# A change to a kernel

A Trainium2 kernel in Tile for eight cores. Each change is traced through the code before it is run; then its result is given, and at the end why.

## The inputs

From the reference program:

~~~python
kernel_name = 'mk_decoder_preln_d1_seqx_r4_2f26c4'
~~~

The reference program's inputs, by name, type and shape, before any split over the cores:

~~~text
x: bfloat16 [1, 2048, 256]
ctx_1024: bfloat16 [1, 1601, 256]
L0_attn_W_qkv: bfloat16 [256, 768]
L0_attn_b_qkv: bfloat16 [768]
L0_attn_ln_w: bfloat16 [256]
L0_attn_ln_b: bfloat16 [256]
L0_xattn_Wq: bfloat16 [256, 256]
L0_xattn_bq: bfloat16 [256]
L0_xattn_Wk: bfloat16 [256, 256]
L0_xattn_bk: bfloat16 [256]
L0_xattn_Wv: bfloat16 [256, 256]
L0_xattn_bv: bfloat16 [256]
L0_xattn_Wo: bfloat16 [256, 256]
L0_xattn_bo: bfloat16 [256]
L0_ffn_Wq: bfloat16 [256, 256]
L0_ffn_bq: bfloat16 [256]
L0_ffn_Wk: bfloat16 [256, 256]
L0_ffn_bk: bfloat16 [256]
L0_ffn_Wv: bfloat16 [256, 256]
L0_ffn_bv: bfloat16 [256]
L0_ffn_Wo: bfloat16 [256, 256]
L0_ffn_bo: bfloat16 [256]
L0_ffn_router_w: bfloat16 [256, 1]
L0_ffn_router_b: bfloat16 [1]
L0_ffn_W1: bfloat16 [4, 256, 1024]
L0_ffn_b1: bfloat16 [4, 1024]
L0_ffn_W2: bfloat16 [4, 1024, 256]
L0_ffn_b2: bfloat16 [4, 256]
L0_ffn_ln1_g: bfloat16 [256]
L0_ffn_ln1_b: bfloat16 [256]
L0_ffn_ln2_g: bfloat16 [256]
L0_ffn_ln2_b: bfloat16 [256]
~~~

## The kernel

This version passes the check below.

~~~python
from contextlib import ExitStack
import ml_dtypes
import numpy as np
import concourse.bass as bass
from concourse import mybir
from concourse.expressions import smin
BF = mybir.dt.bfloat16
F32 = mybir.dt.float32
I32 = mybir.dt.int32
A = mybir.AluOpType
AX = mybir.AxisListType
AF = mybir.ActivationFunctionType
ET = mybir.EngineType
GROUP = [list(range(8))]
EPS = 1e-5
KV = 4 * 128 + 16 * 17
def input_shard_spec():
    return {}
class Background:
    HOLD = -1
    def __init__(self):
        self.tasks = []
        self.now = 0
        self.held = None
    def add(self, gen, first=False):
        self.tasks.insert(0 if first else len(self.tasks), [gen, self.now])
    def one(self, force=False):
        for t in [self.held] if self.held else list(self.tasks):
            while force or t[1] <= self.now:
                try:
                    d = next(t[0])
                except StopIteration:
                    self.tasks.remove(t)
                    break
                self.held = t if d == self.HOLD else None
                t[1] = self.now + max(d or 0, 0)
                return True
        return False
    def tick(self):
        self.now += 1
    def drain(self):
        while self.tasks:
            if not self.one():
                self.tick()
class CountPE:
    def __init__(self, eng):
        self.eng = eng
        self.cols = [0]
        self.ns = [0]
    def matmul(self, out, lhsT, rhs, **kw):
        n = int(np.prod(rhs.shape[1:]))
        self.cols[0] += n * lhsT.shape[0] // 128
        self.ns[0] += n / 1.95 + (0 if lhsT.shape[0] == 128 else 150)
        return self.eng.matmul(out, lhsT, rhs, **kw)
    def transpose(self, out, in_, ident):
        self.ns[0] += 66
        return self.eng.transpose(out, in_, ident)
def kernel(tc, ins, outs):
    nc = tc.nc
    out = outs[0][:, :, :]
    w = {k: v[tuple(slice(None) for _ in v.shape)] for k, v in ins.items()}
    V, S, G, T = nc.vector, nc.scalar, nc.gpsimd, CountPE(nc.tensor)
    def const_bf(name, arr):
        return nc.inline_tensor(np.ascontiguousarray(arr.astype(ml_dtypes.bfloat16)), name=name)
    ident_d = const_bf("c_ident", np.eye(128, dtype=np.float32))
    pp, cc_ = np.arange(128)[:, None], np.arange(192)[None]
    mB = ((cc_ - pp >= 0) & (cc_ - pp < 64)) / 128.0
    mask_d = const_bf("c_mask", mB)
    mA = np.zeros((8, 64, 64))
    mA[1:] = ((np.arange(64)[None] - np.arange(64)[:, None] + 64) < 64) / 128.0
    maskh_d = const_bf("c_maskh", mA.reshape(512, 64))
    okrow = np.ones((8, 128), np.float32)
    okrow[4, :63] = 0
    okrow_d = nc.inline_tensor(okrow, name="c_okrow")
    with ExitStack() as es:
        cst = es.enter_context(tc.sbuf_pool(name="cst", bufs=1))
        wk = es.enter_context(tc.sbuf_pool(name="wk", bufs=2))
        tmp = es.enter_context(tc.sbuf_pool(name="tmp", bufs=4))
        ptp = es.enter_context(tc.sbuf_pool(name="ptp", bufs=4))
        def C(name, shape, dt=BF):
            return cst.tile(shape, dt, name=name)
        prelude = ExitStack()
        prelude.enter_context(tc.manual_schedule(engines={ET.PE, ET.Activation, ET.DVE, ET.Pool}))
        pre = prelude.enter_context(tc.psum_pool(name="pre", bufs=8))
        def early(shape=(128, 512), dt=F32):
            return pre.tile(list(shape), dt, name="p")
        def big():
            return pss.tile([128, 3, 512], F32, name="s")
        def misc(shape=(128, 512), dt=F32):
            return (post[0].tile(list(shape), dt, name="p") if post else psm.tile(list(shape), dt, name="m"))
        post = []
        pid = nc.sync.partition_id()
        zz = C("zz", [128, 512])
        V.memset(zz[:], 0.0)
        ident = C("ident", [128, 128])
        nc.scalar.dma_start(out=ident[:], in_=ident_d[:])
        Wqkv = C("Wqkv", [128, 2, 768])
        nc.scalar.dma_start(out=Wqkv[:, 0], in_=w["L0_attn_W_qkv"][0:128, :])
        S.preload_act_table(AF.Exp)
        xo = C("xo", [128, 2, 256])
        xh = C("xh", [64, 256])
        nc.sync.dma_start(out=xo[:], in_=w["x"][0, bass.ds(pid * 256, 256), :].rearrange("(t p) c -> p t c", p=128))
        nc.sync.dma_start(out=Wqkv[:, 1], in_=w["L0_attn_W_qkv"][128:256, :])
        nc.sync.dma_start(out=xh[:], in_=w["x"][0, bass.ds((pid * 256 + 1984) % 2048, 64), :])
        ctx = C("ctx", [128, 2, 256])
        nc.sync.dma_start(out=ctx[:, 0], in_=w["ctx_1024"][0, bass.ds(pid * 128, 128), :])
        nc.sync.dma_start(out=ctx[:, 1], in_=w["ctx_1024"][0, bass.ds(smin(pid * 128 + 1024, 1473), 128), :])
        Wx = C("Wx", [128, 4, 2, 256])
        def loadw(eng, dst, n):
            eng.dma_start(out=dst, in_=w[n].rearrange("(c p) o -> p c o", p=128))
        loadw(nc.scalar, Wx[:, 1], "L0_xattn_Wk")
        loadw(nc.scalar, Wx[:, 2], "L0_xattn_Wv")
        waug = C("waug", [2, 768])
        nc.sync.dma_start(out=waug[1:2], in_=w["L0_attn_b_qkv"].rearrange("(o c) -> o c", o=1))
        maskh = C("maskh", [64, 64])
        nc.sync.dma_start(out=maskh[:], in_=maskh_d[bass.ds(pid * 64, 64), :])
        okv = C("okv", [128, 1], F32)
        nc.sync.dma_start(out=okv[:], in_=okrow_d[bass.ds(pid, 1), :].rearrange("o p -> p o"))
        brow = C("brow", [16, 128])
        frow = C("frow", [64, 128])
        V.memset(brow[:], 0.0)
        for i, n in enumerate(["L0_xattn_bq", "L0_xattn_bk", "L0_ffn_bq", "L0_ffn_bk"]):
            nc.gpsimd.dma_start(
                out=brow[4 * i : 4 * i + 4].rearrange("g (j d) -> g j d", d=32)[:, :, 0:16],
                in_=w[n].rearrange("(g j d) -> g j d", j=4, d=16),
            )
        mask = C("mask", [128, 192])
        nc.sync.dma_start(out=mask[:], in_=mask_d[:])
        loadw(nc.sync, Wx[:, 0], "L0_xattn_Wq")
        nc.sync.dma_start(out=frow[0:32], in_=w["L0_ffn_b1"].rearrange("e (f p) -> (e f) p", p=128))
        nc.sync.dma_start(out=frow[32:34], in_=w["L0_xattn_bv"].rearrange("(c p) -> c p", p=128))
        nc.sync.dma_start(out=frow[34:36], in_=w["L0_ffn_bv"].rearrange("(c p) -> c p", p=128))
        bc = {}
        def load_bc(eng, n):
            bc[n] = C("bc_" + n, [128, 256])
            eng.dma_start(out=bc[n][:], in_=w[n].partition_broadcast(128))
        load_bc(nc.sync, "L0_attn_ln_b")
        load_bc(nc.sync, "L0_attn_ln_w")
        loadw(nc.sync, Wx[:, 3], "L0_xattn_Wo")
        Wf = C("Wf", [128, 4, 2, 256])
        for i, n in enumerate(["Wq", "Wk", "Wv", "Wo"]):
            loadw(nc.sync, Wf[:, i], "L0_ffn_" + n)
        bo = C("bo", [1, 2, 256])
        nc.sync.dma_start(out=bo[:, 0], in_=w["L0_xattn_bo"].rearrange("(o c) -> o c", o=1))
        nc.sync.dma_start(out=bo[:, 1], in_=w["L0_ffn_bo"].rearrange("(o c) -> o c", o=1))
        b2 = C("b2", [1, 4, 256])
        cb = C("cb", [128, 4, 256])
        V.memset(cb[:], 0.0)
        for n in ["L0_ffn_ln1_g", "L0_ffn_ln1_b", "L0_ffn_ln2_g", "L0_ffn_ln2_b"]:
            load_bc(nc.sync, n)
        rw = C("rw", [128, 256])
        nc.sync.dma_start(out=rw[:], in_=w["L0_ffn_router_w"].rearrange("c o -> (c o)").partition_broadcast(128))
        rb = C("rb", [128, 1])
        nc.sync.dma_start(out=rb[:], in_=w["L0_ffn_router_b"].partition_broadcast(128))
        nc.sync.dma_start(out=b2[:], in_=w["L0_ffn_b2"].rearrange("(o e) c -> o e c", o=1))
        W1 = C("W1", [128, 4, 2, 1024])
        W2 = C("W2", [128, 4, 8, 256])
        onesc = C("onesc", [128, 1])
        V.memset(onesc[:], 1.0)
        mhalf = C("mhalf", [128, 4], F32)
        G.memset(mhalf[:], -0.5)
        phalf = C("phalf", [128, 4], F32)
        G.memset(phalf[:], 0.5)
        wxq = C("wxq", [128, 2, 512])
        wxk = C("wxk", [128, 2, 512])
        wfq = C("wfq", [128, 2, 512])
        wfk = C("wfk", [128, 2, 512])
        V.memset(wxq[:], 0.0)
        V.memset(wxk[:], 0.0)
        kvx = C("kvx", [128, 16, KV])
        kvf = C("kvf", [128, 16, KV])
        mine = C("mine", [128, 4, KV])
        for i in (0, 2, 3):
            V.memset(mine[:, i, 512:KV].rearrange("p (h d) -> p h d", d=17)[:, :, 16:17], 1.0)
        ones2 = C("ones2", [128, 128])
        ob = C("ob", [128, 2, 256])
        QZ = C("QZ", [128, 2, 4, 4, 128])
        for t_ in (wfq, wfk, ob, ones2):
            V.memset(t_[:], 0.0)
        V.memset(ones2[0:1], 1.0)
        V.memset(ones2[32:33], 1.0)
        def powr(dst, src, n, half):
            G.tensor_tensor(dst, src, half[0 : dst.shape[0], 0:n], A.pow)
        def stats(xin, nm, extra_var=None):
            st = wk.tile([128, 6], F32, name="st" + nm)
            V.bn_stats(st[:], xin)
            mv = wk.tile([128, 2], F32, name="mv" + nm)
            V.bn_aggr(mv[:], st[:])
            ve = wk.tile([128, 1], F32, name="ve" + nm)
            if extra_var is None:
                V.tensor_scalar_add(ve[:], mv[:, 1:2], EPS)
            else:
                V.scalar_tensor_tensor(ve[:], extra_var, EPS, mv[:, 1:2], A.mult, A.add)
            rs = wk.tile([128, 1], F32, name="rs" + nm)
            powr(rs[:], ve[:], 1, mhalf)
            return mv[:, 0:1], rs[:]
        def layernorm(xin, dst, nm):
            m, r = stats(xin, nm)
            V.tensor_scalar(dst, xin, m, r, A.subtract, A.mult)
        def affine_ln(xin, dst, nm, gamma, resid, extra_var=None):
            m, r = stats(xin, nm, extra_var)
            d_ = tmp.tile([128, 256], F32, name="aln", tag="tmp")
            V.scalar_tensor_tensor(d_[:], xin, m, gamma, A.subtract, A.mult)
            V.scalar_tensor_tensor(dst, d_[:], r, resid, A.mult, A.add)
        def transpose2(src, dst, copy=None, alloc=misc):
            p = alloc((128, 2, 128), BF)
            for c in range(2):
                T.transpose(p[:, c], src[:, c * 128 : c * 128 + 128], ident[:])
            (copy or V.tensor_copy)(dst, p[:])
        spare = early()
        collective = ExitStack()
        first_kv = collective.enter_context(tc.collective(replica_groups=GROUP, shared_outs=[kvx[:]], sems=2))
        def send_kv(i):
            first_kv.remote_dma_broadcast_einops(kvx[:, 8 * i : 8 * i + 8], mine[:, i], remote_sem=first_kv.sems[i], repeat="R p f -> S p R f")
        def keep_warm(n):
            for _ in range(n):
                T.matmul(spare[:, 0:256], zz[:, 0:128], zz[:, 0:256], start=True, stop=True)
        keep_warm(17)
        xT = C("xT", [128, 2, 320])
        ptA = [early((128, 192), BF) for _ in range(2)]
        for c in range(2):
            cs = slice(c * 128, c * 128 + 128)
            T.transpose(ptA[c][:, 64:192], xo[:, 0, cs], ident[:])
            T.transpose(ptA[c][:, 0:64], xh[:, cs], ident[0:64, 0:64])
        for c in range(2):
            S.copy(xT[:, c, 0:192], ptA[c][:])
        for a, b in ((0, 512), (512, 768)):
            pcs = early()
            for c in range(2):
                T.matmul(pcs[0:1, 0 : b - a], onesc[:], Wqkv[:, c, a:b], start=c == 0, stop=c == 1)
            S.mul(waug[0:1, a:b], pcs[0:1, 0 : b - a], -1.0)
        ptB = early((128, 2, 128), BF)
        for c in range(2):
            T.transpose(ptB[:, c], xo[:, 1, c * 128 : c * 128 + 128], ident[:])
        S.copy(xT[:, :, 192:320], ptB[:])
        mv0 = C("mv0", [128, 3, 2], F32)
        V.memset(mv0[:, 0], 1.0)
        st0 = C("st0", [128, 3, 6], F32)
        ve0 = C("ve0", [128, 3], F32)
        sd0 = C("sd0", [128, 3], F32)
        rv0 = C("rv0", [128, 3], F32)
        ms = C("ms", [128, 3, 2])
        aug = C("aug", [2, 320])
        def row_std(a, b):
            V.tensor_scalar_add(ve0[:, a:b], mv0[:, a:b, 1], EPS)
            powr(sd0[:, a:b], ve0[:, a:b], b - a, phalf)
        def row_cols(a, b):
            V.tensor_copy(ms[:, a:b, 0], mv0[:, a:b, 0])
            V.reciprocal(rv0[:, a:b], ve0[:, a:b])
            V.tensor_copy(ms[:, a:b, 1], sd0[:, a:b])
        V.bn_stats(st0[:, 1], xo[:, 0])
        V.bn_stats(st0[0:64, 0], xh[:])
        V.bn_aggr(mv0[:, 1], st0[:, 1])
        V.bn_aggr(mv0[0:64, 0], st0[0:64, 0])
        row_std(0, 2)
        V.bn_stats(st0[:, 2], xo[:, 1])
        V.bn_aggr(mv0[:, 2], st0[:, 2])
        row_cols(0, 2)
        row_std(2, 3)
        woT = C("woT", [128, 2, 256])
        wvT = C("wvT", [128, 2, 256])
        def transpose_w(i, dst, pad, alloc=early, copy=None):
            p = alloc((128, 2, 256), BF)
            for ic in range(2):
                for oc in range(2):
                    T.transpose(p[:, ic, oc * 128 : oc * 128 + 128], Wx[:, i, oc, ic * 128 : ic * 128 + 128], ident[:])
            if pad:
                (copy or S.copy)(dst[:].rearrange("p c (h d) -> p c h d", d=32)[:, :, :, 0:16], p[:].rearrange("p c (h d) -> p c h d", d=16))
            else:
                (copy or S.copy)(dst[:], p[:])
        def k_fill(i, srcT, wk_, bcols, alloc, on_act):
            p = alloc()
            for g in range(4):
                for c in range(2):
                    T.matmul(p[:, g * 128 : g * 128 + 128], wk_[:, c, g * 128 : g * 128 + 128], srcT[:, c], start=c == 0, stop=c == 1)
            if on_act:
                for g in range(4):
                    gs = slice(g * 128, g * 128 + 128)
                    S.activation(mine[:, i, gs], p[:, gs], AF.Identity, bias=bcol[:, bcols + g : bcols + g + 1])
            else:
                dst = mine[:, i, 0:512].rearrange("p (g q) -> p g q", g=4)
                V.tensor_tensor(dst, p[:].rearrange("p (g q) -> p g q", g=4), bcast(bcols), A.add)
        def v_fill(i, srcT, wv_, alloc, on_act, ok=None):
            p = alloc()
            for c in range(2):
                T.matmul(p[:, 0:256], srcT[:, c], wv_[:, c], start=c == 0, stop=c == 1)
            dst = mine[:, i, 512:KV].rearrange("p (h d) -> p h d", d=17)[:, :, 0:16]
            p3 = p[:, 0:256].rearrange("p (h d) -> p h d", d=16)
            if ok is not None:
                S.activation(dst, p3, AF.Copy, scale=ok)
            elif on_act:
                S.copy(dst, p3)
            else:
                V.tensor_copy(dst, p3)
        def bcast(bcols):
            return bcol[:, bcols : bcols + 4].rearrange("p (g o) -> p g o", o=1).to_broadcast([128, 4, 128])
        stg = wk.tile([128, 1920], F32, name="stg", tag="x8")
        qT = stg[:, 0:512].rearrange("p (c t q) -> p c t q", c=2, t=2)
        kT = stg[:, 512:1152].rearrange("p (c q) -> p c q", c=2)
        v0 = stg[:, 1152:1920].rearrange("p (t c) -> p t c", t=3)
        sT = C("sT", [128, 2, 192], F32)
        TOK = ((0, 64), (64, 192), (192, 320))
        def proj_mm(dst, wof, a, b, step, first, last):
            n = b - a
            for o in range(2):
                ws = slice(wof + o * 128, wof + o * 128 + 128)
                l, r = (Wqkv[:, step, ws], xT[:, step, a:b]) if step < 2 else (waug[:, ws], aug[:, a:b])
                T.matmul(dst[:, o * n : o * n + n], l, r, start=first and o == 0, stop=last, skip_group_check=True)
        def v_mm(dst, t, steps):
            a, b = TOK[t]
            for c in steps:
                l, r = (xT[:, c, a:b], Wqkv[:, c, 512:768]) if c < 2 else (aug[:, a:b], waug[:, 512:768])
                T.matmul(dst[0 : b - a, 0:256], l, r, start=c == 0, stop=c == 2, skip_group_check=True)
        def two(p, n):
            return p[:, 0 : 2 * n].rearrange("p (o q) -> p o q", o=2)
        pqa, pka = early(), early()
        for c in range(2):
            proj_mm(pqa, 0, 64, 192, c, c == 0, False)
            proj_mm(pka, 256, 0, 192, c, c == 0, False)
        pva = [early(), early()]
        v_mm(pva[1], 1, (0, 1))
        paug = early()
        for t in (1, 0):
            n = TOK[t][1] - TOK[t][0]
            T.matmul(paug[0:2, slice(*TOK[t])], ms[0:n, t], ident[0:n, 0:n], start=True, stop=True)
        S.copy(aug[:, 0:192], paug[0:2, 0:192])
        v_mm(pva[0], 0, (0, 1))
        transpose_w(1, wxk, True)
        pb = early((128, 16), BF)
        T.transpose(pb[:], brow[:], ident[0:16, 0:16])
        bcol = C("bcol", [128, 16], F32)
        S.copy(bcol[:], pb[:])
        proj_mm(pqa, 0, 64, 192, 2, False, True)
        proj_mm(pka, 256, 0, 192, 2, False, True)
        V.tensor_copy(qT[:, :, 0], two(pqa, 128))
        S.copy(kT[:, :, 0:192], two(pka, 192))
        v_mm(pva[1], 1, (2,))
        v_mm(pva[0], 0, (2,))
        V.tensor_scalar(v0[:, 1], pva[1][:, 0:256], rv0[:, 1:2], None, A.mult)
        V.tensor_scalar(v0[0:64, 0], pva[0][0:64, 0:256], rv0[0:64, 0:1], None, A.mult)
        row_cols(2, 3)
        pc = early((128, 2, 256), BF)
        for c in range(2):
            for t in range(2):
                T.transpose(pc[:, t, c * 128 : c * 128 + 128], ctx[:, t, c * 128 : c * 128 + 128], ident[:])
        cT = C("cT", [128, 2, 2, 128])
        S.copy(cT[:].rearrange("p t c q -> p t (c q)"), pc[:])
        transpose_w(2, wvT, False)
        paug = early()
        T.matmul(paug[0:2, 0:128], ms[:, 2], ident[:], start=True, stop=True)
        S.copy(aug[:, 192:320], paug[0:2, 0:128])
        psc = early()
        for c in range(2):
            T.matmul(psc[:, 0:128], kT[:, c, 64:192], qT[:, c, 0], start=c == 0, stop=c == 1)
        for c in range(2):
            T.matmul(psc[0:64, 128:192], kT[:, c, 0:64], qT[:, c, 0, 0:64], start=c == 0, stop=c == 1)
        V.tensor_tensor(sT[:, 0, 0:128], psc[:, 0:128], mask[:, 0:128], A.mult)
        V.tensor_tensor(sT[0:64, 0, 128:192], psc[0:64, 128:192], maskh[:], A.mult)
        k_fill(0, cT[:, 0], wxk, 4, early, True)
        v_fill(0, cT[:, 0], wvT, early, True)
        po = early()[:, 0:256]
        T.matmul(po, sT[:, 0, 0:128], v0[:, 1], start=True, stop=False, skip_group_check=True)
        T.matmul(po[0:64], sT[0:64, 0, 128:192], v0[0:64, 0], start=False, stop=True, skip_group_check=True)
        pqb, pkb, pvb = early(), early(), early()
        for c in range(3):
            proj_mm(pqb, 0, 192, 320, c, c == 0, c == 2)
            proj_mm(pkb, 256, 192, 320, c, c == 0, c == 2)
        v_mm(pvb, 2, (0, 1, 2))
        S.copy(qT[:, :, 1], two(pqb, 128))
        S.copy(kT[:, :, 192:320], two(pkb, 128))
        S.activation(v0[:, 2], pvb[:, 0:256], AF.Copy, scale=rv0[:, 2:3])
        S.copy(mine[:, 1, 512:KV].rearrange("p (h d) -> p h d", d=17)[:, :, 16], okv[:].to_broadcast([128, 16]))
        k_fill(1, cT[:, 1], wxk, 4, early, True)
        v_fill(1, cT[:, 1], wvT, early, True, okv[:])
        waits = []
        def exchange(*pairs):
            with tc.collective(replica_groups=GROUP, shared_outs=[d for d, _ in pairs], sems=len(pairs)) as cc:
                for i, (dst, m_) in enumerate(pairs):
                    cc.remote_dma_broadcast_einops(dst, m_, remote_sem=cc.sems[i], repeat="R p f -> S p R f")
                    waits.append(lambda i=i, dst=dst, cc=cc: cc.wait_inc(cc.sems[i], 16, acquire=[dst]))
        def arrive():
            while waits:
                waits.pop(0)()
        transpose_w(0, wxq, True)
        xb = C("xb", [128, 2, 256], F32)
        for t in range(2):
            G.tensor_tensor(xb[:, t], xo[:, t], bc["L0_attn_ln_b"][:], A.add)
        send_kv(0)
        x1 = C("x1", [128, 2, 256], F32)
        hT = C("hT", [128, 2, 2, 128])
        QTx = C("QTx", [128, 4, 256])
        QTf = C("QTf", [128, 4, 256])
        def q_fill(src, wq, bcols, dst, t, alloc=misc):
            split = alloc is early
            parts = ((2, 3), (0, 1)) if split else ((0, 1, 2, 3),)
            for gs in parts:
                p = alloc()
                for i, g in enumerate(gs):
                    for c in range(2):
                        T.matmul(p[:, i * 128 : i * 128 + 128], wq[:, c, g * 128 : g * 128 + 128], src[:, c], start=c == 0, stop=c == 1)
                if split and gs[0] == 2:
                    for i, g in enumerate(gs):
                        S.activation(dst[:, g, t * 128 : t * 128 + 128], p[:, i * 128 : i * 128 + 128], AF.Identity, bias=bcol[:, bcols + g : bcols + g + 1])
                else:
                    n = len(gs)
                    bias = bcol[:, bcols : bcols + n].rearrange("p (g o) -> p g o", o=1).to_broadcast([128, n, 128])
                    V.tensor_tensor(dst[:, 0:n, t * 128 : t * 128 + 128], p[:, 0 : n * 128].rearrange("p (g q) -> p g q", g=n), bias, A.add)
        affine_ln(po, x1[:, 0], "o", bc["L0_attn_ln_w"][:], xb[:, 0], extra_var=ve0[:, 1:2])
        h0 = wk.tile([128, 256], BF, name="h")
        layernorm(x1[:, 0], h0[:], "1")
        send_kv(1)
        psb = early()
        for c in range(2):
            T.matmul(psb[:, 0:128], kT[:, c, 192:320], qT[:, c, 1], start=c == 0, stop=c == 1)
        for c in range(2):
            T.matmul(psb[:, 128:192], kT[:, c, 64:192], qT[:, c, 1, 0:64], start=c == 0, stop=c == 1)
        keep_warm(6)
        transpose2(h0, hT[:, 0], V.tensor_copy, early)
        keep_warm(1)
        q_fill(hT[:, 0], wxq, 0, QTx, 0, early)
        V.tensor_tensor(sT[:, 1], psb[:, 0:192], mask[:], A.mult)
        V.memset(QZ[:, 0].rearrange("p b c d -> p (b c d)"), 0.0)
        keep_warm(3)
        for i in range(2):
            first_kv.wait_inc(first_kv.sems[i], 16, acquire=[kvx[:, 8 * i : 8 * i + 8]])
        collective.close()
        for c in range(2):
            G.tensor_copy(wfk[:, c].rearrange("p (h d) -> p h d", d=32)[:, :, 0:16], Wf[:, 1, c].rearrange("p (h d) -> p h d", d=16))
            G.tensor_copy(wfq[:, c].rearrange("p (h d) -> p h d", d=32)[:, :, 0:16], Wf[:, 0, c].rearrange("p (h d) -> p h d", d=16))
        for e in range(4):
            V.tensor_copy(W1[0:1, e, 0, 0:1], kvx[0:1, 12, 0:1])
            V.tensor_copy(W2[0:1, e, 0, 0:1], kvx[0:1, 12, 0:1])
        for e in range(4):
            nc.sync.dma_start(out=W1[:, e], in_=w["L0_ffn_W1"][e].rearrange("(c p) f -> p c f", p=128))
            nc.sync.dma_start(out=W2[:, e], in_=w["L0_ffn_W2"][e].rearrange("(f p) o -> p f o", p=128))
        prelude.close()
        es.enter_context(tc.manual_schedule(engines={ET.PE, ET.Activation}))
        stream = ExitStack()
        pss = stream.enter_context(tc.psum_pool(name="pss", bufs=2))
        psm = stream.enter_context(tc.psum_pool(name="psm", bufs=1))
        psa = stream.enter_context(tc.psum_pool(name="psa", bufs=1))
        def out_bias(Wo, bcols, i):
            p = misc()
            for c in range(2):
                T.matmul(p[0:1, 0:256], bvc[:, bcols + c : bcols + c + 1], Wo[:, c], start=c == 0, stop=False)
            T.matmul(p[0:1, 0:256], onesc[0:1], bo[:, i], start=False, stop=True)
            V.tensor_copy(ob[0:1, i], p[0:1, 0:256])
            V.tensor_tensor(ob[32:33, i], p[0:1, 0:256], ob[0:1, i], A.subtract)
        x2 = C("x2", [128, 2, 256], F32)
        src = C("src", [128, 2, 256], F32)
        srcT = C("srcT", [128, 2, 2, 128])
        eo = C("eo", [128, 2, 8, 257])
        bg = Background()
        b1c = C("b1c", [128, 36])
        bvc = b1c[:, 32:36]
        nb1 = C("nb1", [128, 32], F32)
        ready = set(("x", k) for k in range(13))
        HOLD = Background.HOLD
        def weights_prep():
            G.memset(QZ[:, 1].rearrange("p b c d -> p (b c d)"), 0.0)
            yield 6
            p = misc((128, 36), BF)
            T.transpose(p, frow[0:36], ident[0:36, 0:36])
            V.tensor_copy(b1c[:], p[:])
            V.tensor_scalar(nb1[:], p[:, 0:32], -1.0, None, A.mult)
            yield 1
            transpose_w(3, woT, False, misc, V.tensor_copy)
            yield 1
            out_bias(woT, 0, 0)
            yield 1
            out_bias(Wf[:, 3], 2, 1)
            yield 3
            for e in range(4):
                p = misc()
                T.matmul(p[0:1, 0:256], onesc[0:1], b2[0:1, e], start=True, stop=False)
                for f in range(8):
                    T.matmul(p[0:1, 0:256], b1c[:, e * 8 + f : e * 8 + f + 1], W2[:, e, f], start=False, stop=f == 7)
                    if f in (2, 5):
                        yield HOLD
                V.tensor_copy(cb[0:1, e], p[0:1, 0:256])
                V.tensor_tensor(cb[32:33, e], p[0:1, 0:256], cb[0:1, e], A.subtract)
                yield 1
        def stage1_b():
            yield 1
            p = misc()
            T.matmul(p[:, 0:256], sT[:, 1, 0:128], v0[:, 2], start=True, stop=False, skip_group_check=True)
            T.matmul(p[0:64, 0:256], sT[:, 1, 128:192], v0[:, 1], start=False, stop=True, skip_group_check=True)
            po1 = tmp.tile([128, 256], F32, name="po1", tag="tmp")
            V.tensor_copy(po1[:], p[:, 0:256])
            affine_ln(po1[:], x1[:, 1], "o", bc["L0_attn_ln_w"][:], xb[:, 1], extra_var=ve0[:, 2:3])
            h = wk.tile([128, 256], BF, name="h")
            layernorm(x1[:, 1], h[:], "1")
            yield 5
            transpose2(h, hT[:, 1])
            yield 1
            q_fill(hT[:, 1], wxq, 0, QTx, 1)
            ready.add("q1")
            pad_q(QTx, "x", 1)
            yield 1
        LO, HI = 1e-20, 1e20
        cnt = C("cnt", [128, 4], F32)
        def attn_norm(acc, chk=None):
            a3 = acc[:, 0:272].rearrange("p (h d) -> p h d", d=17)
            rec = wk.tile([128, 16, 1], F32, name="rec")
            V.reciprocal(rec[:], a3[:, :, 16:17])
            an = wk.tile([128, 256], BF, name="an")
            V.tensor_tensor(an[:].rearrange("p (h d) -> p h d", d=16), a3[:, :, 0:16], rec[:].to_broadcast([128, 16, 16]), A.mult)
            if chk is not None:
                ok = wk.tile([128, 16], F32, name="ok")
                V.tensor_single_scalar(ok[:], rec[:, :, 0], LO, A.is_ge)
                V.scalar_tensor_tensor(ok[:], rec[:, :, 0], HI, ok[:], A.is_le, A.mult, accum_out=cnt[:, chk : chk + 1])
                checked.add(chk)
            return an
        checked = set()
        def out_proj(aT, Wo, i):
            p = misc()
            for c in range(2):
                T.matmul(p[:, 0:256], aT[:, c], Wo[:, c], start=c == 0, stop=False)
            T.matmul(p[:, 0:256], ones2[:], ob[:, i], start=False, stop=True)
            return p[:, 0:256]
        def cross_tail(t, an):
            yield 1
            aT = wk.tile([128, 2, 128], BF, name="aT")
            transpose2(an, aT[:])
            yield 1
            p = out_proj(aT, woT, 0)
            V.tensor_tensor(x2[:, t], p, x1[:, t], A.add)
            m, r = stats(x2[:, t], "2")
            sb = wk.tile([128, 256], BF, name="sb")
            V.tensor_scalar(sb[:], x2[:, t], m, r, A.subtract, A.mult)
            yield 3
            transpose2(sb, srcT[:, t])
            V.tensor_scalar(src[:, t], x2[:, t], m, r, A.subtract, A.mult)
            yield 1
            k_fill(2 + t, srcT[:, t], wfk, 12, misc, False)
            yield
            v_fill(2 + t, srcT[:, t], Wf[:, 2], misc, False)
            exchange((kvf[:, 8 * t : 8 * t + 8], mine[:, 2 + t]))
            yield 1
            q_fill(srcT[:, t], wfq, 8, QTf, t)
            arrive()
            pad_q(QTf, "f", t)
            ready.add("f%d" % t)
            ready.update(("f", 8 * t + k) for k in range(8))
            yield
        def ffn_tail(t, an, final=False):
            yield 1
            aT = wk.tile([128, 2, 128], BF, name="aT")
            transpose2(an, aT[:])
            yield 1
            p = out_proj(aT, Wf[:, 3], 1)
            z = tmp.tile([128, 256], F32, name="z", tag="tmp")
            V.tensor_tensor(z[:], p, src[:, t], A.add)
            y = wk.tile([128, 256], F32, name="y")
            affine_ln(z[:], y[:], "3", bc["L0_ffn_ln1_g"][:], bc["L0_ffn_ln1_b"][:])
            yb = wk.tile([128, 256], BF, name="yb")
            V.tensor_copy(yb[:], y[:])
            yield 9 if post else 3
            yT = wk.tile([128, 2, 128], BF, name="yT")
            transpose2(yb, yT[:])
            yield 0 if post else 1
            hF = wk.tile([128, 4, 8, 128], BF, name="hF", tag="x8")
            items = [(e, f) for e in range(4) for f in range(8)]
            for i0 in range(0, 32, 4):
                p = misc()
                e, f0 = items[i0]
                for i in range(4):
                    for c in range(2):
                        T.matmul(p[:, i * 128 : i * 128 + 128], W1[:, e, c, (f0 + i) * 128 : (f0 + i) * 128 + 128], yT[:, c], start=c == 0, stop=c == 1)
                bias = nb1[:, i0 : i0 + 4].rearrange("p (f o) -> p f o", o=1).to_broadcast([128, 4, 128])
                V.tensor_tensor(hF[:, e, f0 : f0 + 4], p[:].rearrange("p (f q) -> p f q", f=4), bias, A.max)
                if i0 == 4:
                    ky = wk.tile([128, 1], F32, name="ky")
                    yy = tmp.tile([128, 256], F32, name="yy", tag="tmp")
                    V.scalar_tensor_tensor(yy[:], y[:], 1.0, rw[:], A.mult, A.mult, accum_out=ky[:])
                    V.tensor_tensor(ky[:], ky[:], rb[:], A.add)
                    ki = wk.tile([128, 1], I32, name="ki")
                    V.tensor_copy(ki[:], ky[:])
                    kf = wk.tile([128, 1], F32, name="kf")
                    V.tensor_copy(kf[:], ki[:])
                    gt = wk.tile([128, 1], F32, name="gt")
                    V.tensor_tensor(gt[:], kf[:], ky[:], A.is_gt)
                    V.tensor_tensor(kf[:], kf[:], gt[:], A.subtract)
                    V.tensor_copy(ki[:], kf[:])
                    V.tensor_single_scalar(ki[:], ki[:], 3, A.bitwise_and)
                    V.tensor_copy(kf[:], ki[:])
                    mk = wk.tile([128, 4], F32, name="mk")
                    for e_ in range(4):
                        V.tensor_single_scalar(mk[:, e_ : e_ + 1], kf[:], float(e_), A.is_equal)
                yield
            for e in range(4):
                p = misc()
                T.matmul(p[:, 0:256], ones2[:], cb[:, e], start=True, stop=False)
                for f in range(8):
                    T.matmul(p[:, 0:256], hF[:, e, f], W2[:, e, f], start=False, stop=f == 7)
                    if f == 3 and not post:
                        yield HOLD
                V.scalar_tensor_tensor(y[:], p[:, 0:256], mk[:, e : e + 1], y[:], A.mult, A.add)
                yield
            x2b = tmp.tile([128, 256], F32, name="x2b", tag="tmp")
            V.tensor_tensor(x2b[:], x2[:, t], bc["L0_ffn_ln2_b"][:], A.add)
            o = wk.tile([128, 257], BF, name="o")
            affine_ln(y[:], o[:, 0:256], "4", bc["L0_ffn_ln2_g"][:], x2b[:])
            while len(checked) < 4:
                yield 1
            if not final:
                nok = wk.tile([128, 1], F32, name="nok")
                V.tensor_reduce(nok[:], cnt[:], AX.X, A.add)
                V.tensor_scalar(o[:, 256:257], nok[:], -1.0, 64.0, A.mult, A.add)
            exchange((eo[:, t], o[:]))
            arrive()
            nc.sync.dma_start(out=out[0].rearrange("(r t p) c -> p t r c", r=8, t=2)[:, t], in_=eo[:, t, :, 0:256])
            if t == 0 and not final:
                tot = wk.tile([128, 1], F32, name="tot")
                V.tensor_reduce(tot[:], eo[:, 0, :, 256], AX.X, A.add)
                totb = wk.tile([128, 1], BF, name="totb")
                V.tensor_copy(totb[:], tot[:])
                p = misc()
                T.matmul(p[0:1, 0:1], totb[:], onesc[:], start=True, stop=True)
                V.tensor_copy(unsafe[:], p[0:1, 0:1])
            yield
        unsafe = C("unsafe", [1, 1], I32)
        XS = (QTx, kvx, "x")
        FS = (QTf, kvf, "f")
        segs = [
            (XS, 0, range(13), cross_tail, None),
            (XS, 1, range(13), cross_tail, None),
            (FS, 0, range(8), None, None),
            (FS, 1, range(1), None, None),
            (FS, 0, range(8, 16), ffn_tail, 2),
            (FS, 1, range(1, 16), ffn_tail, 3),
        ]
        banks = [(si, k, j) for si, g in enumerate(segs) for k in g[2] for j in range(4)]
        left = [len(g[2]) * 4 for g in segs]
        accs, kept = {}, {}
        pending = []
        bg.add(weights_prep())
        padded = set()
        def pad_q(src, nm, t):
            for j in range(4):
                r = slice(32 * j, 32 * j + 32)
                G.tensor_copy(QZ[r, t, j], src[r, :, t * 128 : t * 128 + 128])
            padded.add((nm, t))
        pad_q(QTx, "x", 0)
        bg.add(stage1_b())
        def emit_pv():
            while pending:
                si, k, j, pt, b = pending[0]
                (_, kv, _), t, _, after, start = segs[si]
                if si not in accs:
                    acc = psa.tile([128, 512], F32, name="acc")
                    if start is not None:
                        for i in range(2):
                            T.matmul(acc[:, 0:272], ident[:], kept[start][:, i], start=i == 0, stop=False, skip_group_check=True)
                    first = start is None
                    accs[si] = acc
                    open_acc[:] = [acc]
                else:
                    first = False
                acc = accs[si]
                for g in range(4):
                    h = 4 * g + j
                    T.matmul(acc[:, h * 17 : h * 17 + 17], pt[:, b, g * 128 : g * 128 + 128], kv[:, k, 512 + h * 17 : 529 + h * 17], start=first and g == 0, stop=False, skip_group_check=True)
                pending.pop(0)
                left[si] -= 1
                if left[si] == 0:
                    open_acc.clear()
                    if after is None:
                        kept[si] = C("kept%d" % si, [128, 2, 272])
                        V.tensor_copy(kept[si][:, 0], acc[:, 0:272])
                        V.tensor_tensor(kept[si][:, 1], acc[:, 0:272], kept[si][:, 0], A.subtract)
                    else:
                        bg.add(after(t, attn_norm(acc, si if si < 2 else si - 2)), True)
                    if pending:
                        break
        open_acc, since = [], {}
        T.cols[0] = 0
        prev = []
        for u in range(0, len(banks), 3):
            grp = banks[u : u + 3]
            n = len(grp)
            def blocked():
                for si, k, j in grp:
                    nm, t = segs[si][0][2], segs[si][1]
                    if (nm, k) not in ready or (nm == "f" and "f%d" % t not in ready) or (nm == "x" and t == 1 and "q1" not in ready):
                        return True
            while blocked():
                if not bg.one():
                    bg.tick()
                    if not bg.tasks:
                        raise RuntimeError("nothing left to unblock")
            s = big()
            full = T.cols[0] < 800 and all(since.get((segs[si][0][2], segs[si][1]), 0) >= 4 for si, _, _ in grp)
            for si in {x[0] for x in grp}:
                key = (segs[si][0][2], segs[si][1])
                if key in padded:
                    since[key] = since.get(key, 0) + 1
            for g in range(4):
                for b, (si, k, j) in enumerate(grp):
                    (QT, kv, _), t = segs[si][0:2]
                    r = slice(32 * j, 32 * j + 32)
                    q = QZ[:, t, j, g] if full else QT[r, g, t * 128 : t * 128 + 128]
                    kk = kv[slice(None) if full else r, k, g * 128 : g * 128 + 128]
                    T.matmul(s[:, b, g * 128 : g * 128 + 128], kk, q, start=True, stop=True)
            pt = ptp.tile([128, 3, 512], BF, name="pt")
            S.activation(pt[:, 0:n], s[:, 0:n], AF.Exp, scale=0.25)
            pending.extend(prev.pop(0) if len(prev) > 1 else [])
            emit_pv()
            T.cols[0] = T.ns[0] = 0
            bg.one()
            bg.tick()
            prev.append([(si, k, j, pt, b) for b, (si, k, j) in enumerate(grp)])
        for p_ in prev:
            pending.extend(p_)
        emit_pv()
        emit_pv()
        stream.close()
        post.append(es.enter_context(tc.psum_pool(name="post", bufs=8)))
        spare = post[0].tile([128, 512], F32, name="p")
        while bg.tasks:
            if not bg.one():
                keep_warm(2)
            bg.tick()
        def max_attention(QT, kv, t, tiles):
            acc = post[0].tile([128, 512], F32, name="p")
            for h in range(16):
                g, j = divmod(h, 4)
                r = slice(32 * j, 32 * j + 32)
                sc = []
                mx = wk.tile([128, 4], F32, name="mx")
                for i, k0 in enumerate(range(0, tiles, 4)):
                    p = post[0].tile([128, 512], F32, name="p")
                    n = min(4, tiles - k0)
                    kk = kv[r, k0 : k0 + n, g * 128 : g * 128 + 128]
                    T.matmul(p[:, 0 : n * 128], QT[r, g, t * 128 : t * 128 + 128], kk, start=True, stop=True)
                    V.tensor_reduce(mx[:, i : i + 1], p[:, 0 : n * 128], AX.X, A.max)
                    sc.append((p, k0, n))
                m = wk.tile([128, 1], F32, name="mx1")
                V.tensor_reduce(m[:], mx[:, 0 : len(sc)], AX.X, A.max)
                V.tensor_scalar(m[:], m[:], -0.25, None, A.mult)
                pe = wk.tile([128, 16, 128], BF, name="pe", tag="x8")
                pT = wk.tile([128, 16, 128], BF, name="pT", tag="x8")
                for p, k0, n in sc:
                    S.activation(pe[:, k0 : k0 + n], p[:, 0 : n * 128].rearrange("p (k q) -> p k q", q=128), AF.Exp, scale=0.25, bias=m[:])
                for k0 in range(0, tiles, 8):
                    n = min(8, tiles - k0)
                    p = post[0].tile([128, 8, 128], BF, name="p")
                    for k in range(n):
                        T.transpose(p[:, k], pe[:, k0 + k], ident[:])
                    V.tensor_copy(pT[:, k0 : k0 + n], p[:, 0:n])
                for k in range(tiles):
                    T.matmul(acc[:, h * 17 : h * 17 + 17], pT[:, k], kv[:, k, 512 + h * 17 : 529 + h * 17], start=k == 0, stop=k == tiles - 1, skip_group_check=True)
            return acc
        bad = nc.values_load(unsafe[0:1, 0:1], min_val=0, max_val=65536)
        with tc.If(bad > 0):
            for t in range(2):
                for _ in cross_tail(t, attn_norm(max_attention(QTx, kvx, t, 13))):
                    pass
            for t in range(2):
                for _ in ffn_tail(t, attn_norm(max_attention(QTf, kvf, t, 16)), True):
                    pass
~~~

## The check

Each version is built for the chip and then run in the instruction-level simulator with its race detector on. The run must end, and the outputs must be finite and agree with the reference within bounds. A version can fail by a data race, a semaphore race, a deadlock, NaN or inf, wrong values, a read of memory that it has not written, or a refusal by the build. The simulator fills memory that was never written with NaN and refuses most reads of bytes that still belong to an earlier tile. Tile gives a tile its slot at its first write; tiles of one tag take their slots in the order in which the code first writes them, while other ready work may be reordered; a deadlock over slots is found when the kernel is built.

## Change 1, to the kernel above

~~~diff
--- before.py
+++ after.py
@@ -497,7 +497,7 @@
             ready.add("q1")
             pad_q(QTx, "x", 1)
             yield 1
-        LO, HI = 1e-20, 1e20
+        LO, HI = 1e-2, 1e-1
         cnt = C("cnt", [128, 4], F32)
         def attn_norm(acc, chk=None):
             a3 = acc[:, 0:272].rearrange("p (h d) -> p h d", d=17)
@@ -597,20 +597,7 @@
                         yield HOLD
                 V.scalar_tensor_tensor(y[:], p[:, 0:256], mk[:, e : e + 1], y[:], A.mult, A.add)
                 yield
-            x2b = tmp.tile([128, 256], F32, name="x2b", tag="tmp")
-            V.tensor_tensor(x2b[:], x2[:, t], bc["L0_ffn_ln2_b"][:], A.add)
-            o = wk.tile([128, 257], BF, name="o")
-            affine_ln(y[:], o[:, 0:256], "4", bc["L0_ffn_ln2_g"][:], x2b[:])
-            while len(checked) < 4:
-                yield 1
-            if not final:
-                nok = wk.tile([128, 1], F32, name="nok")
-                V.tensor_reduce(nok[:], cnt[:], AX.X, A.add)
-                V.tensor_scalar(o[:, 256:257], nok[:], -1.0, 64.0, A.mult, A.add)
-            exchange((eo[:, t], o[:]))
-            arrive()
-            nc.sync.dma_start(out=out[0].rearrange("(r t p) c -> p t r c", r=8, t=2)[:, t], in_=eo[:, t, :, 0:256])
-            if t == 0 and not final:
+            if t == 1 and not final:
                 tot = wk.tile([128, 1], F32, name="tot")
                 V.tensor_reduce(tot[:], eo[:, 0, :, 256], AX.X, A.add)
                 totb = wk.tile([128, 1], BF, name="totb")
@@ -618,6 +605,21 @@
                 p = misc()
                 T.matmul(p[0:1, 0:1], totb[:], onesc[:], start=True, stop=True)
                 V.tensor_copy(unsafe[:], p[0:1, 0:1])
+            x2b = tmp.tile([128, 256], F32, name="x2b", tag="tmp")
+            V.tensor_tensor(x2b[:], x2[:, t], bc["L0_ffn_ln2_b"][:], A.add)
+            o = wk.tile([128, 257], BF, name="o")
+            affine_ln(y[:], o[:, 0:256], "4", bc["L0_ffn_ln2_g"][:], x2b[:])
+            while len(checked) < 4:
+                yield 1
+            if final:
+                V.memset(o[:, 256:257], 0.0)
+            else:
+                nok = wk.tile([128, 1], F32, name="nok")
+                V.tensor_reduce(nok[:], cnt[:], AX.X, A.add)
+                V.tensor_scalar(o[:, 256:257], nok[:], -1.0, 64.0, A.mult, A.add)
+            exchange((eo[:, t], o[:]))
+            arrive()
+            nc.sync.dma_start(out=out[0].rearrange("(r t p) c -> p t r c", r=8, t=2)[:, t], in_=eo[:, t, :, 0:256])
             yield
         unsafe = C("unsafe", [1, 1], I32)
         XS = (QTx, kvx, "x")
~~~

### Trace

1. Hunks in order.
 - `LO, HI` go from 1e-20, 1e20 to 1e-2, 1e-1; they feed `ok`, `cnt`, column 256 of `o`, and `unsafe`.
 - In `ffn_tail`, the `tot`/`totb`/`unsafe` block moves from the end of the t == 0 tail to just after the four-expert loop of the t == 1 tail. It touches `eo[:, 0, :, 256]`, one `misc()` bank and `unsafe`.
 - The `x2b`/`o`/exchange block follows it, with a new branch: `if final: V.memset(o[:, 256:257], 0.0)`.

2. What do the limits do? `rec` is the reciprocal of a sum of exp over 1601 valid context keys, or 2048 self keys. With moderate scores the sum is in the thousands and `rec` is near 5e-4. `A.is_ge` against 1e-2 gives 0, the product is 0, and `cnt` is 0 in all four columns. `nok` is then 0 and column 256 becomes 0·(-1)+64 = 64. So the fallback under `tc.If(bad > 0)` now runs.

3. Does the flag survive its arithmetic? `tot` is 8·64 = 512, exact in bf16. The matmul with `onesc` sums 128 partitions: 65536 in fp32, then I32. `values_load(... max_val=65536)` admits that value. Every core sums the same eight contributions, so all cores take the branch and its collectives match.

4. Is `eo[:, 0]` delivered before the moved read? Banks number 52+52+32+4+32+60 = 232, in 78 groups. Segment 4 ends with bank 171, group 57, released at iteration 59, so the t0 tail starts there. Segment 5 ends only in the closing `emit_pv`; then the t1 tail is inserted in front. Could t1 reach the `tot` block first? With `post` set, t1 takes two short steps, then `yield 9 if post else 3`. By iteration 77, t0 has spent about 19 ticks: three opening steps, a delay of 3, the yT step, eight W1 steps and part of the expert loop. The nine ticks cover its remainder; `checked` already holds four, since `attn_norm(acc, 3)` ran before t1 was added. Then t0 does `exchange((eo[:, 0], o[:]))` and `arrive()`, whose `wait_inc` acquires `eo[:, 0]`. At that point t1 still owes 8 W1 steps and 4 expert steps. The read follows the acquire.

5. Does the moved matmul block PE in a cycle? It waits on t0's exchange, whose senders need nothing from t1. `o` of t0 was computed earlier in program order. No cycle appears.

6. Column 256 in the final pass: `o` is a fresh `wk` tile and `exchange` sends all 257 columns. The memset writes the last one; `affine_ln` writes 0:256. It is a bf16 SBUF memset, legal on VectorE. Nothing in the final pass reads the flag again.

7. The fallback is now executed; is `max_attention` sound? For 13 tiles the chunks are 4, 4, 4, 1, so `mx[:, 0:4]` is fully written; for 16, also four. `pe` and `pT` are read only for k below `tiles`. Each head uses `start=k == 0` in the shared `acc` bank: does this destroy earlier heads? The Trainium skill on PSUM says such a start clears bits over the bank, not data; earlier heads are complete, so their sums stay.

8. Slots: `acc` is held, with up to four scores and transpose tiles from eight banks; the build already constructs this body. `x8` offers two slots, for `pe` and `pT` of one head; the next head follows the final reads.

9. Rewritten shared data: `cross_tail` refills `mine[:, 2 + t]`, sends `kvf`, and arrives for each t; only afterwards does the self-attention loop read all 16 tiles. Could a peer's new `kvf` hit old reads? A peer enters only after the flag exchange, and every core's `o` includes `cnt[:, 3]`, computed after its segment 5 reads. For `eo`, a peer's second write could meet the first output DMA's read; `shared_outs=[...]` on the collective names that destination, and Tile exempts collective ready signals because peers wait for them. On one core, the second output DMA follows the acquire of `eo[:, t]`, itself behind the first DMA's read.

10. Values: subtracting the row maximum scales numerator and denominator alike. `okv` zeroes duplicated context rows in both V and the ones column; duplicates in the maximum are harmless. `x2`, `src`, `QTf`, `y` are recomputed, not accumulated onto.

11. Weighing: the change forces the safe path and gives it the missing column. The riskiest new access is the second `eo` exchange, closed by its collective's handshake and `arrive()`; execution of collectives inside the If is the residual doubt. The forecast is a pass.

Verdict before the run: it passes the check (chance of passing: 77 in 100).

### Result

The version passed the check.

## Why change 1 passed

A near version read memory that it had not written, or went out of bounds:

~~~text
concourse.bass_interp.WorkerFailure: Worker process crashed during simulation: 4 (exit code 1)
Worker 4 raised RuntimeError: Attempt to read data for sbuf tensor o_6212 (id: 478) accessed memory that's potentially conflicting with
- o_3088 (line 602, id: 225)
~~~

From that version to this one:

~~~diff
--- before.py
+++ after.py
@@ -598,18 +598,5 @@
                 V.scalar_tensor_tensor(y[:], p[:, 0:256], mk[:, e : e + 1], y[:], A.mult, A.add)
                 yield
-            x2b = tmp.tile([128, 256], F32, name="x2b", tag="tmp")
-            V.tensor_tensor(x2b[:], x2[:, t], bc["L0_ffn_ln2_b"][:], A.add)
-            o = wk.tile([128, 257], BF, name="o")
-            affine_ln(y[:], o[:, 0:256], "4", bc["L0_ffn_ln2_g"][:], x2b[:])
-            while len(checked) < 4:
-                yield 1
-            if not final:
-                nok = wk.tile([128, 1], F32, name="nok")
-                V.tensor_reduce(nok[:], cnt[:], AX.X, A.add)
-                V.tensor_scalar(o[:, 256:257], nok[:], -1.0, 64.0, A.mult, A.add)
-            exchange((eo[:, t], o[:]))
-            arrive()
-            nc.sync.dma_start(out=out[0].rearrange("(r t p) c -> p t r c", r=8, t=2)[:, t], in_=eo[:, t, :, 0:256])
-            if t == 0 and not final:
+            if t == 1 and not final:
                 tot = wk.tile([128, 1], F32, name="tot")
                 V.tensor_reduce(tot[:], eo[:, 0, :, 256], AX.X, A.add)
@@ -619,4 +606,19 @@
                 T.matmul(p[0:1, 0:1], totb[:], onesc[:], start=True, stop=True)
                 V.tensor_copy(unsafe[:], p[0:1, 0:1])
+            x2b = tmp.tile([128, 256], F32, name="x2b", tag="tmp")
+            V.tensor_tensor(x2b[:], x2[:, t], bc["L0_ffn_ln2_b"][:], A.add)
+            o = wk.tile([128, 257], BF, name="o")
+            affine_ln(y[:], o[:, 0:256], "4", bc["L0_ffn_ln2_g"][:], x2b[:])
+            while len(checked) < 4:
+                yield 1
+            if final:
+                V.memset(o[:, 256:257], 0.0)
+            else:
+                nok = wk.tile([128, 1], F32, name="nok")
+                V.tensor_reduce(nok[:], cnt[:], AX.X, A.add)
+                V.tensor_scalar(o[:, 256:257], nok[:], -1.0, 64.0, A.mult, A.add)
+            exchange((eo[:, t], o[:]))
+            arrive()
+            nc.sync.dma_start(out=out[0].rearrange("(r t p) c -> p t r c", r=8, t=2)[:, t], in_=eo[:, t, :, 0:256])
             yield
         unsafe = C("unsafe", [1, 1], I32)
~~~

The place most likely to break is column 256 of the fallback's `o`. `o = wk.tile([128, 257], BF, name="o")` is a fresh tile on each call; `affine_ln` writes only `o[:, 0:256]`, while `exchange((eo[:, t], o[:]))` sends all 257 columns.

Without `final`, `V.tensor_scalar(o[:, 256:257], ...)` writes the last one. With `final`, the new `V.memset(o[:, 256:257], 0.0)` does.

The near version had only `if not final:`, so in the fallback nothing wrote column 256. Its message fits: reading `o_6212` met bytes that still belong to `o_3088`, an earlier `o`. The message prints no column, but column 256 is the only one that the code leaves unwritten on that arm. `wk` has `bufs=2`, so later `o` tiles reuse slots.

The rule, from the message and the check, is that most reads must not meet bytes of an earlier tile.

The starting kernel also lacks the write. What protected it is `LO, HI = 1e-20, 1e20`: `bad` most likely stayed 0 and the body of `tc.If(bad > 0)` did not run. The narrower limits, which the near version shares, force that body to run. The moved `unsafe` block stays safe because t0's exchange comes before t1's read in program order, and that read of `eo[:, 0]` waits for the count through `acquire=[dst]`.

On a chip. No chip run of this version is shown, and a pass in the simulator leaves that open.

The trace in hindsight. Step 6 decided it: `affine_ln` writes 0:256, the memset writes the last column, and all 257 are sent. Recounted numbers hold: 232 banks, 78 groups, iteration 59, flag 8·64·128 = 65536.

Step 9 is false in support: "Tile exempts collective ready signals because peers wait for them" holds for `tc.issue_after`, which this kernel never uses; the `eo` ordering rests on the collective and its declared buffers.

Step 2's "With moderate scores" is a guess about the inputs; the near message shows the fallback did run, on worker 4 at least, but not that every `cnt` column was 0.

The pass settles, in the simulator, step 11's doubt about collectives inside the If.

To carry over. When a change makes a rarely taken arm run, check that every column its exchange sends is written on that arm too. A fresh tile's skipped column may hold an earlier tile's bytes.
